# A change to a kernel

A Trainium2 kernel in raw Bass. Each change is traced through the code before it is run; then its result is given, and at the end why.

## The inputs

The reference program's inputs, by name, type and shape:

~~~text
x: float32 [32, 512, 640]
ctx_2048: float32 [32, 77, 1024]
L0_xattn_to_q_w: float32 [640, 640]
L0_xattn_to_k_w: float32 [1024, 640]
L0_xattn_to_v_w: float32 [1024, 640]
L0_xattn_to_k_object_w: float32 [1024, 640]
L0_xattn_to_v_object_w: float32 [1024, 640]
L0_xattn_to_k_others_w: float32 [1024, 640]
L0_xattn_to_v_others_w: float32 [1024, 640]
L0_xattn_to_k_ip_w: float32 [1024, 640]
L0_xattn_to_v_ip_w: float32 [1024, 640]
L0_xattn_to_out_w: float32 [640, 640]
L0_xattn_to_out_b: float32 [640]
~~~

## The kernel

This version passes the check below.

~~~python
import concourse.bass as bass
from concourse import mybir
from contextlib import ExitStack
F32, F32R = mybir.dt.float32, mybir.dt.float32r
ALU = mybir.AluOpType
ACT = mybir.ActivationFunctionType
AX = mybir.AxisListType
B, S, C = 32, 512, 640
N_TXT, CA = 77, 1024
HD = 32
P = 128
CC = C // P
KC = CA // P
QT = S // P
HG = P // HD
GK = HG * N_TXT
SQ = 32
KB = -(-N_TXT // SQ)
ROW = (HG - 1) * N_TXT + KB * SQ + 1
CQ = C // (P // SQ)
CK = CA // (P // SQ)
SCALE = HD ** -0.5
TOK = B * N_TXT
HALF = C // 2
DMA = 16
TB = 256
BLOCKS = -(-TOK // TB)
LAST = TOK - (BLOCKS - 1) * TB
WSLOTS = 8
BANKS = 8
OUTS = 4
CTILES = TB // P
def orders(*steps):
    return [[(word[0], int(word[1:] or 0)) for word in step.split()] for step in steps]
TENSOR = orders("S Q0 Q1 Q2 Q3 Q4 P3 V",
                "S Q0 Q1 Q2 Q3 Q4 P4 V",
                "S Q0 Q1 Q2 Q3 Q4 O0 V",
                "S Q0 Q1 Q2 Q3 Q4 O1 V",
                "S O2 Q0 Q1 Q2 Q3 Q4 V")
SCALAR = orders("S0 S1 S2 S3 D3 V",
                "S0 S1 S2 S3 V",
                "S0 S1 S2 S3 V",
                "S0 S1 S2 S3 E0 X0 X1 X2 X3 X4 V",
                "S0 S1 S2 S3 E1 E2 V")
VECTOR = orders("M W Z0 R0 Q R1 T0 Z1 R2 T1 R3 T2 Z2 T3 P3",
                "M W Z3 R0 Q R1 T0 Y0 R2 T1 R3 T2 Y1 T3 P4",
                "M W Z4 R0 Q R1 T0 Y2 R2 T1 R3 T2 Y3 T3 O0",
                "M W Y4 R0 Q R1 T0 R2 T1 R3 T2 T3 X0 X1 O1",
                "M X2 X3 X4 W R0 R1 T0 O2 R2 T1 Q R3 T2 T3")
POOL = orders(*["N0 N1 N2 N3"] * CC)
XT = 3
def tokens_of(j):
    return LAST if j == BLOCKS - 1 else TB
def cross_attention(nc, x, ctx, wq, wk, wv, wo, bias, out):
    k_scratch = nc.dram_tensor("k_scratch", (C, TOK), F32, kind="Internal").ap()
    v_scratch = nc.dram_tensor("v_scratch", (TOK, C), F32, kind="Internal").ap()
    p_scratch = nc.dram_tensor("p_scratch", (2, KB, P, HG * P), F32, kind="Internal").ap()
    with ExitStack() as stack:
        def sbuf(name, shape, dtype=F32):
            return stack.enter_context(nc.sbuf_tensor(name, shape, dtype))
        kept = {
            "x_raw": sbuf("x_raw", [P, 2, S // SQ, CQ]),
            "wq": sbuf("wq_split", [P, 2, CC, C], F32R),
            "wo": sbuf("wo_split", [P, 2, CC, C], F32R),
        }
        x_loaded = stack.enter_context(nc.semaphore("x_loaded"))
        x_v = x.rearrange("b (n q) (i c) -> b i q n c", q=SQ, i=P // SQ)
        out_v = out.rearrange("b (n q) (i c) -> b i q n c", q=SQ, i=P // SQ)
        project_context(nc, ctx, wq, wk, wv, wo, kept, k_scratch, v_scratch, x_v, x_loaded)
        attend(nc, x_v, bias, out_v, kept, k_scratch, v_scratch, p_scratch, x_loaded)
def project_context(nc, ctx, wq, wk, wv, wo, kept, k_scratch, v_scratch, x_v, x_loaded):
    with ExitStack() as stack:
        def sbuf(name, shape, dtype=F32):
            return stack.enter_context(nc.sbuf_tensor(name, shape, dtype))
        def sem(name):
            return stack.enter_context(nc.semaphore(name))
        I = P // SQ
        wq_s, wo_s = kept["wq"], kept["wo"]
        stage = kept["x_raw"][:, :, :, :].rearrange("p a n c -> p (a n c)").rearrange("p (w c) -> p w c", c=C)
        wk_s = sbuf("wk_split", [P, 2, KC, C], F32R)
        wv_s = sbuf("wv_split", [P, 2, KC, C], F32R)
        ctx_raw = sbuf("ctx_raw", [P, 2, TB // SQ, CK])
        ctx_turned = sbuf("ctx_turned", [P, 2, 2, TB])
        ctx_t = [sbuf(f"ctx_t{i}", [P, 2, KC, TB], F32R) for i in range(2)]
        kv_out = sbuf("kv_out", [P, OUTS, HALF])
        bank = [stack.enter_context(nc.psum_tensor(f"p1_bank{i}", [P, 512], F32)) for i in range(BANKS)]
        LOADS = ([(wk, k, 2) for k in range(0, KC, 2)] + [(wv, k, 2) for k in range(0, KC, 2)]
                 + [(wq, 0, 2), (wq, 2, 2), (wq, 4, 1)] + [(wo, 0, 2), (wo, 2, 2), (wo, 4, 1)])
        CHUNKS = [(load, dram, k0 + k) for load, (dram, k0, count) in enumerate(LOADS) for k in range(count)]
        WK, WV, WQ, WO = (range(a, b) for a, b in
                          ((0, KC), (KC, 2 * KC), (2 * KC, 2 * KC + CC), (2 * KC + CC, 2 * KC + 2 * CC)))
        SPLIT_INTO = [wk_s] * KC + [wv_s] * KC + [wq_s] * CC + [wo_s] * CC
        def staged(n):
            chunk = stage[:, n % WSLOTS, :]
            return chunk.rearrange("p (i k s) -> p k i s", i=I, s=SQ) if n in WO else chunk
        def split_part(n, part):
            chunk = SPLIT_INTO[n][:, part, CHUNKS[n][2], :]
            return chunk.rearrange("p (k i s) -> p k i s", i=I, s=SQ) if n in WO else chunk
        w_loaded = [sem(f"w_loaded{i}") for i in range(len(LOADS))]
        w_high, w_split = sem("w_high"), sem("w_split")
        first_loaded = [sem(f"first_loaded{i}") for i in range(2)]
        c_loaded = [sem(f"c_loaded{i}") for i in range(2)]
        t_turned, t_high, t_split = sem("t_turned"), sem("t_high"), sem("t_split")
        unit_done, unit_copied = sem("unit_done"), sem("unit_copied")
        unit_stored = [sem(f"unit_stored{i}") for i in range(OUTS)]
        ctx_v = ctx.rearrange("(n q) (i c) -> i q n c", q=SQ, i=I)
        TU = KC // 2
        VU = CTILES * 2
        def v_units(j):
            return [(t0, min(P, tokens_of(j) - t0), hf) for t0 in range(0, tokens_of(j), P) for hf in range(2)]
        def first_unit(kind, j):
            if j < 2:
                return CC * j if kind == "K" else 2 * CC + VU * j
            return (CC + VU) * j + (CC if kind == "V" else 0)
        block = stack.enter_context(nc.Block())
        @block.sync
        def _(sp):
            def load_block(j):
                if j >= 2:
                    sp.wait_ge(t_turned, TU * (j - 1))
                n0, n1 = j * TB // SQ, (j * TB + tokens_of(j)) // SQ
                for i in range(I):
                    sp.dma_start(ctx_raw[i * SQ:(i + 1) * SQ, j % 2, 0:n1 - n0, :], ctx_v[i][:, n0:n1, :])\
                      .then_inc(c_loaded[j % 2], DMA)
            def load_weights(which):
                for load in which:
                    dram, k0, count = LOADS[load]
                    n = CHUNKS.index((load, dram, k0))
                    if n + count > WSLOTS:
                        sp.wait_ge(w_split, n + count - WSLOTS)
                    w0 = n % WSLOTS
                    if dram is wo:
                        for w in range(count):
                            sp.dma_start(stage[:, (n + w) % WSLOTS, :], wo[(k0 + w) * P:(k0 + w + 1) * P, :])\
                              .then_inc(w_loaded[load], DMA)
                    else:
                        rows = dram.rearrange("(i k s) c -> i s k c", i=I, s=SQ)
                        for i in range(I):
                            sp.dma_start(stage[i * SQ:(i + 1) * SQ, w0:w0 + count, :], rows[i][:, k0:k0 + count, :])\
                              .then_inc(w_loaded[load], DMA)
            def load_first_half(half):
                c0 = half * CK // 2
                for i in range(I):
                    sp.dma_start(ctx_raw[i * SQ:(i + 1) * SQ, 0, :, c0:c0 + CK // 2],
                                 ctx_v[i][:, 0:TB // SQ, c0:c0 + CK // 2]).then_inc(first_loaded[half], DMA)
            load_first_half(0)
            load_weights(range(0, 2))
            load_first_half(1)
            load_weights(range(2, 4))
            load_block(1)
            load_weights(range(4, 8))
            load_block(2)
            load_weights(range(8, 11))
            load_block(3)
            load_weights(range(11, 14))
            load_block(4)
            sp.wait_ge(w_split, len(CHUNKS))
            for i in range(I):
                sp.dma_start(kept["x_raw"][i * SQ:(i + 1) * SQ, 0, :, :], x_v[0][i]).then_inc(x_loaded, DMA)
            for j in range(5, BLOCKS):
                load_block(j)
        @block.gpsimd
        def _(pool):
            def store_keys(j):
                tokens = tokens_of(j)
                for m in range(CC):
                    n = first_unit("K", j) + m
                    pool.wait_ge(unit_copied, n + 1)
                    pool.dma_start(k_scratch[m * P:(m + 1) * P, bass.ds(j * TB, tokens)],
                                   kv_out[:, n % OUTS, 0:tokens]).then_inc(unit_stored[n % OUTS], DMA)
            def store_values(j):
                for u, (t0, rows, hf) in enumerate(v_units(j)):
                    n = first_unit("V", j) + u
                    pool.wait_ge(unit_copied, n + 1)
                    pool.dma_start(v_scratch[bass.ds(j * TB + t0, rows), hf * HALF:(hf + 1) * HALF],
                                   kv_out[0:rows, n % OUTS, :]).then_inc(unit_stored[n % OUTS], DMA)
            store_keys(0)
            store_keys(1)
            store_values(0)
            store_values(1)
            for j in range(2, BLOCKS):
                store_keys(j)
                store_values(j)
            for i in range(OUTS):
                pool.wait_ge(unit_stored[i], DMA * len(range(i, (CC + VU) * BLOCKS, OUTS)))
        @block.scalar
        def _(act):
            def split_weights(which):
                for n in which:
                    load, dram, _ = CHUNKS[n]
                    act.wait_ge(w_loaded[load], DMA * (LOADS[load][2] if dram is wo else I))
                    nc.scalar.activation(split_part(n, 0), staged(n),
                                         ACT.Copy).then_inc(w_high, 1)
            def context_high(j, u):
                tokens = tokens_of(j)
                if j >= 2:
                    act.wait_ge(unit_done, first_unit("V", j - 2) + VU)
                act.wait_ge(t_turned, TU * j + u + 1)
                nc.scalar.activation(ctx_t[j % 2][:, 0, 2 * u:2 * u + 2, 0:tokens],
                                     ctx_turned[:, u % 2, :, 0:tokens], ACT.Copy).then_inc(t_high, 1)
            def keys_out(j, m):
                n, tokens = first_unit("K", j) + m, tokens_of(j)
                act.wait_ge(unit_done, n + 1)
                if n >= OUTS:
                    act.wait_ge(unit_stored[n % OUTS], DMA * (n // OUTS))
                nc.scalar.activation(kv_out[:, n % OUTS, 0:tokens], bank[n % BANKS][:, 0:tokens],
                                     ACT.Copy, scale=SCALE).then_inc(unit_copied, 1)
            def values_out(j):
                for u, (_, rows, _) in enumerate(v_units(j)):
                    n = first_unit("V", j) + u
                    act.wait_ge(unit_done, n + 1)
                    act.wait_ge(unit_stored[n % OUTS], DMA * (n // OUTS))
                    nc.scalar.activation(kv_out[0:rows, n % OUTS, :], bank[n % BANKS][0:rows, 0:HALF],
                                         ACT.Copy).then_inc(unit_copied, 1)
            for u in range(TU):
                context_high(0, u)
                split_weights(WK[2 * u:2 * u + 2])
            for u in range(TU):
                context_high(1, u)
            for m in range(CC - 1):
                keys_out(0, m)
            split_weights(WV[0:4])
            keys_out(0, CC - 1)
            split_weights(WV[4:8])
            for m in range(CC):
                keys_out(1, m)
            values_out(0)
            for u in range(TU):
                context_high(2, u)
            values_out(1)
            for j in range(2, BLOCKS):
                for m in range(CC):
                    keys_out(j, m)
                    if m < TU and j < BLOCKS - 1:
                        context_high(j + 1, m)
                    if j == 2:
                        split_weights(WQ[m:m + 1])
                    if j == 3:
                        split_weights(WO[m:m + 1])
                values_out(j)
        @block.vector
        def _(dve):
            def split_weights(which):
                for n in which:
                    dve.wait_ge(w_high, n + 1)
                    nc.vector.tensor_tensor(split_part(n, 1), staged(n), split_part(n, 0).bitcast(F32),
                                            ALU.subtract).then_inc(w_split, 1)
            def turn_context(j, u):
                n = tokens_of(j) // SQ
                if j == 0 and u % (TU // 2) == 0:
                    dve.wait_ge(first_loaded[u // (TU // 2)], DMA * I)
                if j > 0 and u == 0:
                    dve.wait_ge(c_loaded[j % 2], DMA * I * ((j + 1) // 2))
                if TU * j + u >= 2:
                    dve.wait_ge(t_split, TU * j + u - 1)
                blocks_in = ctx_raw[:, j % 2, 0:n, 2 * u * SQ:2 * (u + 1) * SQ]
                nc.vector.transpose(ctx_turned[:, u % 2, :, 0:n * SQ].rearrange("p k (n q) -> p k n q", q=SQ),
                                    blocks_in.rearrange("p n (k q) -> p k n q", q=SQ)).then_inc(t_turned, 1)
            def context_low(j, u):
                tokens = tokens_of(j)
                dve.wait_ge(t_high, TU * j + u + 1)
                nc.vector.tensor_tensor(ctx_t[j % 2][:, 1, 2 * u:2 * u + 2, 0:tokens],
                                        ctx_turned[:, u % 2, :, 0:tokens],
                                        ctx_t[j % 2][:, 0, 2 * u:2 * u + 2, 0:tokens].bitcast(F32),
                                        ALU.subtract).then_inc(t_split, 1)
            def next_context(j):
                turn_context(j, 0)
                for u in range(TU):
                    if u + 1 < TU:
                        turn_context(j, u + 1)
                    context_low(j, u)
            for u in range(TU):
                turn_context(0, u)
                context_low(0, u)
                split_weights(WK[2 * u:2 * u + 2])
            next_context(1)
            split_weights(WV)
            next_context(2)
            for j in range(2, BLOCKS):
                for m in range(CC):
                    if m < TU and j < BLOCKS - 1:
                        turn_context(j + 1, m)
                        context_low(j + 1, m)
                    if j == 2:
                        split_weights(WQ[m:m + 1])
                    if j == 3:
                        split_weights(WO[m:m + 1])
        @block.tensor
        def _(pe):
            PASSES = ((0, 0), (1, 0), (0, 1))
            def clear_bank(n):
                if n >= BANKS:
                    pe.wait_ge(unit_copied, n - BANKS + 1)
            def keys_part(j, m, k):
                tokens, n = tokens_of(j), first_unit("K", j) + m
                if k == 0:
                    clear_bank(n)
                if m == 0 and k % 2 == 0:
                    pe.wait_ge(t_split, TU * j + k // 2 + 1)
                for i, (a, b) in enumerate(PASSES):
                    last = nc.tensor.matmul(bank[n % BANKS][:, 0:tokens], wk_s[:, a, k, m * P:(m + 1) * P],
                                            ctx_t[j % 2][:, b, k, 0:tokens], start=k == 0 and i == 0,
                                            stop=k == KC - 1 and i == 2)
                if k == KC - 1:
                    last.then_inc(unit_done, 1)
            def keys(j):
                for m in range(CC):
                    for k in range(KC):
                        keys_part(j, m, k)
            def values(j):
                units = v_units(j)
                if j == 0:
                    pe.wait_ge(w_split, WV[-1] + 1)
                for u, (t0, rows, hf) in enumerate(units):
                    n = first_unit("V", j) + u
                    clear_bank(n)
                    for k in range(KC):
                        for i, (a, b) in enumerate(PASSES):
                            last = nc.tensor.matmul(bank[n % BANKS][0:rows, 0:HALF],
                                                    ctx_t[j % 2][:, a, k, t0:t0 + rows],
                                                    wv_s[:, b, k, hf * HALF:(hf + 1) * HALF],
                                                    start=k == 0 and i == 0, stop=k == KC - 1 and i == 2)
                    last.then_inc(unit_done, 1)
            for k in range(KC):
                pe.wait_ge(w_split, k + 1)
                for m in range(CC):
                    keys_part(0, m, k)
            keys(1)
            values(0)
            values(1)
            for j in range(2, BLOCKS):
                keys(j)
                values(j)
def attend(nc, x_v, bias, out_v, kept, k_scratch, v_scratch, p_scratch, x_loaded):
    with ExitStack() as stack:
        def sbuf(name, shape, dtype=F32):
            return stack.enter_context(nc.sbuf_tensor(name, shape, dtype))
        def sem(name):
            return stack.enter_context(nc.semaphore(name))
        x_raw, wq_s, wo_s = kept["x_raw"], kept["wq"], kept["wo"]
        x_blocks = x_raw[:, 0, :, :]
        x_turned = [x_raw[:, 1, :, :].rearrange("p n c -> p (n c)").rearrange("p (c s) -> p c s", s=S)]
        x_turned += [sbuf(f"x_turned{i}", [P, CC, S]) for i in range(1, XT)]
        out_blocks = sbuf("out_blocks", [P, S // SQ, CQ])
        x_t = sbuf("x_t", [P, 2, CC, S], F32R)
        o_t = [sbuf(f"o_t{i}", [P, 2, CC, S], F32R) for i in range(2)]
        q_t = [sbuf(f"q_t{i}", [P, S]) for i in range(2)]
        turned = [sbuf(f"turned{i}", [P, KB, HG, QT, SQ]) for i in range(2)]
        probs_t = [sbuf(f"probs_t{i}", [N_TXT, P // SQ, HG, P]) for i in range(2)]
        v_sb = sbuf("v_sb", [N_TXT, CC, P])
        probs = sbuf("probs", [P, QT, ROW])
        negmax = sbuf("negmax", [P, 2, QT, HG])
        sums = sbuf("sums", [P, 2, QT, HG])
        rsum = sbuf("rsum", [P, 2, QT, HG])
        k_sb = [sbuf(f"k_sb{i}", [P, CC, N_TXT]) for i in range(2)]
        bias_t = sbuf("bias_t", [P, CC])
        bank = [stack.enter_context(nc.psum_tensor(f"p2_bank{i}", [P, 512], F32)) for i in range(4)]
        s_bank = stack.enter_context(nc.psum_tensor("p2_scores", [P, HG, 512], F32))
        q_bank, pv_bank, fill_bank = bank[0], bank[1], bank[2:4]
        bias_loaded = sem("bias_loaded")
        k_loaded = [sem(f"k_loaded{i}") for i in range(2)]
        v_loaded = [sem(f"v_loaded{i}") for i in range(CC)]
        scores_clear, s_done, max_ready, exp_done = sem("scores_clear"), sem("s_done"), sem("max_ready"), sem("exp_done")
        rsum_ready, probs_ready = sem("rsum_ready"), sem("probs_ready")
        probs_zero, probs_turned, pv_done = sem("probs_zero"), sem("probs_turned"), sem("pv_done")
        probs_written = [sem(f"probs_written{i}") for i in range(2)]
        probs_read = [sem(f"probs_read{i}") for i in range(2)]
        q_done, q_ready = sem("q_done"), sem("q_ready")
        ot_high, ot_ready = sem("ot_high"), sem("ot_ready")
        xt_turned, xt_high, xt_ready = sem("xt_turned"), sem("xt_high"), sem("xt_ready")
        out_done, out_added, out_turned, out_stored = (sem("out_done"), sem("out_added"), sem("out_turned"),
                                                       sem("out_stored"))
        def heads_of(t):
            return probs[:, t, 0:GK].rearrange("p (h k) -> p h k", k=N_TXT)
        def tiles_of(columns):
            return columns.rearrange("p (t i q) -> p t i q", t=QT, q=SQ)
        def rows_of(columns):
            return columns.rearrange("p (i t q) -> p t i q", t=QT, q=SQ)
        def squares_of(t):
            whole = probs[:, t, :]
            return bass.AP(whole.tensor, whole.offset, [whole.ap[0], [N_TXT, HG], [SQ, KB], [1, SQ]])
        TILES = CC * QT
        def batches(body):
            for b in range(B):
                body(b, b % 2, min(b, 2), b == B - 1)
        def steps(order, b, parity, age, last):
            for g in range(CC):
                for kind, k in order[g]:
                    left_out = (kind == "O" and age == 0 or kind in "PZ" and age < 2 or kind in "XY" and last
                                or kind == "V" and age == 0 and g < 2 or kind == "W" and age == 0 and g < 3
                                or kind == "Q" and last and g == CC - 1)
                    if not left_out:
                        yield g, (parity + g) % 2, kind, k
        def before(b, g, parity, lag):
            return (b, g - lag, parity) if g >= lag else (b - 1, CC - lag + g, 1 - parity)
        def after(b, g):
            return (b, g + 1) if g < CC - 1 else (b + 1, 0)
        block = stack.enter_context(nc.Block())
        @block.sync
        def _(sp):
            def load_k(b, parity):
                sp.dma_start(k_sb[parity][:, :, :],
                             k_scratch[:, bass.ds(b * N_TXT, N_TXT)].rearrange("(g p) t -> p g t", p=P))\
                  .then_inc(k_loaded[parity], DMA)
            def load_v(b, g):
                sp.dma_start(v_sb[:, g, :], v_scratch[bass.ds(b * N_TXT, N_TXT), g * P:(g + 1) * P])\
                  .then_inc(v_loaded[g], DMA)
            def store_out(b, i):
                sp.wait_ge(out_turned, CC * (b + 1))
                sp.dma_start(out_v[b][i], out_blocks[i * SQ:(i + 1) * SQ, :, :]).then_inc(out_stored, DMA)
            def write_probs(n, slot):
                sp.wait_ge(probs_turned, QT * (n + 1))
                sp.dma_start(p_scratch[slot].rearrange("k p c -> p k c"),
                             turned[slot][:, :, :, :, :].rearrange("p k h t q -> p k (h t q)"))\
                  .then_inc(probs_written[slot], DMA)
            def read_probs(n, slot):
                sp.wait_ge(probs_written[slot], DMA // 2 * (n - slot) + DMA)
                for k in range(KB):
                    rows = min(SQ, N_TXT - k * SQ)
                    sp.dma_start(probs_t[slot][k * SQ:k * SQ + rows, :, :, :].rearrange("p i h c -> p i (h c)"),
                                 p_scratch[slot, k].rearrange("(i p) c -> p i c", p=SQ)[0:rows])\
                      .then_inc(probs_read[slot], DMA)
            for i in range(P // SQ):
                sp.dma_start(bias_t[i * SQ:(i + 1) * SQ, :], bias.rearrange("(i k s) -> i s k", i=P // SQ, s=SQ)[i],
                             allow_slow_non_contiguous=True)\
                  .then_inc(bias_loaded, DMA)
            load_k(0, 0)
            for g in range(CC):
                load_v(0, g)
            def body(b, parity, age, last):
                for g in range(CC):
                    n, slot = CC * b + g, (parity + g) % 2
                    if n > 2:
                        sp.wait_ge(pv_done, n - 2)
                        if n + 2 < CC * B:
                            load_v(*divmod(n + 2, CC))
                    if not (age == 0 and g == 0):
                        read_probs(n - 1, 1 - slot)
                    if g in (2, 3) and age > 1:
                        store_out(b - 2, 2 * g - 4)
                        store_out(b - 2, 2 * g - 3)
                    if g == 0 and not last:
                        if age > 0:
                            sp.wait_ge(s_done, CC * b)
                        load_k(b + 1, 1 - parity)
                    write_probs(n, slot)
            batches(body)
            sp.wait_ge(pv_done, CC * B - 2)
            read_probs(CC * B - 1, (CC * B - 1) % 2)
            for b in (B - 2, B - 1):
                for i in range(P // SQ):
                    store_out(b, i)
            sp.wait_ge(out_stored, DMA * (P // SQ) * B)
        @block.gpsimd
        def _(pool):
            nc.gpsimd.memset(probs[:, :, GK:ROW], 0.0).then_inc(probs_zero, 1)
            def normalise(b, g, slot, t):
                pool.wait_ge(rsum_ready, TILES * b + QT * g + t + 1)
                nc.gpsimd.tensor_tensor(heads_of(t), heads_of(t),
                                        rsum[:, slot, t, :].unsqueeze(2).to_broadcast([P, HG, N_TXT]),
                                        ALU.mult).then_inc(probs_ready, 1)
            def body(b, parity, age, last):
                for g, slot, kind, k in steps(POOL, b, parity, age, last):
                    normalise(b, g, slot, k)
            batches(body)
        @block.scalar
        def _(act):
            def load_x(b, i):
                act.wait_ge(xt_turned, CC * b)
                act.dma_start(x_blocks[i * SQ:(i + 1) * SQ, :, :], x_v[b][i]).then_inc(x_loaded, DMA)
            def exps(b, g, slot, t):
                if t == 0:
                    act.wait_ge(max_ready, CC * b + g + 1)
                if not (isinstance(b, int) and CC * b + g == 0):
                    act.wait_ge(probs_turned, TILES * b + QT * (g - 1) + t + 1)
                for h in range(HG):
                    last = nc.scalar.activation(heads_of(t)[:, h, :], s_bank[:, h, t * N_TXT:(t + 1) * N_TXT],
                                                ACT.Exp, bias=negmax[:, slot, t, h:h + 1],
                                                accum_out=sums[:, slot, t, h:h + 1])
                last.then_inc(exp_done, 1)
            def ot_high_part(b, g, parity):
                act.wait_ge(pv_done, CC * b + g + 1)
                nc.scalar.activation(o_t[parity][:, 0, g, :], pv_bank[:, :], ACT.Copy).then_inc(ot_high, 1)
            def xt_high_part(b, c):
                act.wait_ge(xt_turned, CC * b + c + 1)
                if not (isinstance(b, int) and b == 0):
                    act.wait_ge(q_done, CC * b)
                nc.scalar.activation(x_t[:, 0, c, :], x_turned[b % XT][:, c, :], ACT.Copy).then_inc(xt_high, 1)
            for c in range(CC):
                xt_high_part(0, c)
            for i in range(P // SQ):
                load_x(1, i)
            def body(b, parity, age, last):
                for g, slot, kind, k in steps(SCALAR, b, parity, age, last):
                    if kind == "S":
                        exps(b, g, slot, k)
                    elif kind == "V":
                        ot_high_part(*before(b, g, parity, 2))
                    elif kind == "X":
                        xt_high_part(b + 1, k)
                    elif kind == "D" and 0 < b < B - 1:
                        load_x(b + 1, k)
                    elif kind == "E" and b + 2 < B:
                        load_x(b + 2, k)
            batches(body)
            for g in (CC - 2, CC - 1):
                ot_high_part(B - 1, g, (B - 1) % 2)
        @block.vector
        def _(dve):
            def maxima(b, g, slot):
                dve.wait_ge(s_done, CC * b + g + 1)
                nc.vector.tensor_reduce(negmax[:, slot, :, :],
                                        s_bank[:, :, 0:QT * N_TXT].rearrange("p h (t k) -> p t h k", k=N_TXT),
                                        AX.X, ALU.max, negate=True).then_inc(max_ready, 1)
            def reciprocals(b, g, slot, t):
                dve.wait_ge(exp_done, TILES * b + QT * g + t + 1)
                nc.vector.reciprocal(rsum[:, slot, t, :], sums[:, slot, t, :]).then_inc(rsum_ready, 1)
            def turn_probs(b, g, slot, t):
                n = CC * b + g
                if isinstance(n, int) and n == 0 and t == 0:
                    dve.wait_ge(probs_zero, 1)
                dve.wait_ge(probs_ready, TILES * b + QT * g + t + 1)
                if t == 0 and not (isinstance(n, int) and n < 2):
                    dve.wait_ge(probs_written[slot], DMA // 2 * (n - slot))
                nc.vector.transpose(turned[slot][:, :, :, t, :].rearrange("p k h q -> p h k q"),
                                    squares_of(t)).then_inc(probs_turned, 1)
            def copy_q(n, slot):
                dve.wait_ge(q_done, n + 1)
                if not (isinstance(n, int) and n < 2):
                    dve.wait_ge(s_done, n - 1)
                nc.vector.tensor_copy(tiles_of(q_t[slot][:, :]), rows_of(q_bank[:, :])).then_inc(q_ready, 1)
            def ot_low_part(b, g, parity):
                dve.wait_ge(ot_high, CC * b + g + 1)
                nc.vector.tensor_tensor(o_t[parity][:, 1, g, :], pv_bank[:, :], o_t[parity][:, 0, g, :].bitcast(F32),
                                        ALU.subtract).then_inc(ot_ready, 1)
            def turn_x(b, c):
                if c == 0:
                    dve.wait_ge(x_loaded, DMA * (P // SQ) * (b + 1))
                nc.vector.transpose(x_turned[b % XT][:, c, :].rearrange("p (n q) -> p n q", q=SQ),
                                    x_blocks[:, :, c * SQ:(c + 1) * SQ]).then_inc(xt_turned, 1)
            def xt_low_part(b, c):
                dve.wait_ge(xt_high, CC * b + c + 1)
                nc.vector.tensor_tensor(x_t[:, 1, c, :], x_turned[b % XT][:, c, :], x_t[:, 0, c, :].bitcast(F32),
                                        ALU.subtract).then_inc(xt_ready, 1)
            def add_output(b, k):
                n = CC * b + k
                if n == 0:
                    dve.wait_ge(bias_loaded, DMA * (P // SQ))
                dve.wait_ge(out_done, n + 1)
                tile = x_turned[b % XT][:, k, :]
                nc.vector.scalar_tensor_tensor(tile, fill_bank[n % 2][:, :], bias_t[:, k:k + 1], tile,
                                               ALU.add, ALU.add).then_inc(out_added, 1)
            def turn_output(b, k):
                dve.wait_ge(out_added, CC * b + k + 1)
                if b > 0:
                    dve.wait_ge(out_stored, DMA * (P // SQ) * b)
                nc.vector.transpose(out_blocks[:, :, k * SQ:(k + 1) * SQ],
                                    x_turned[b % XT][:, k, :].rearrange("p (n q) -> p n q", q=SQ))\
                  .then_inc(out_turned, 1)
            for c in range(CC):
                turn_x(0, c)
            for c in range(CC):
                xt_low_part(0, c)
            copy_q(0, 0)
            def body(b, parity, age, last):
                for g, slot, kind, k in steps(VECTOR, b, parity, age, last):
                    if kind == "M":
                        maxima(b, g, slot)
                    elif kind == "R":
                        reciprocals(b, g, slot, k)
                    elif kind == "T":
                        turn_probs(b, g, slot, k)
                    elif kind == "W":
                        ot_low_part(*before(b, g, parity, 3))
                    elif kind == "Q":
                        copy_q(CC * b + g + 1, 1 - slot)
                    elif kind == "X":
                        xt_low_part(b + 1, k)
                    elif kind == "Y":
                        turn_x(b + 1, k)
                    elif kind == "O":
                        add_output(b - 1, k)
                    elif kind == "P":
                        add_output(b - 2, k)
                    elif kind == "Z":
                        turn_output(b - 2, k)
            batches(body)
            ot_low_part(B - 1, CC - 3, (B - 1) % 2)
            for k in range(3):
                turn_output(B - 2, k)
            add_output(B - 2, 3)
            turn_output(B - 2, 3)
            ot_low_part(B - 1, CC - 2, (B - 1) % 2)
            add_output(B - 2, 4)
            turn_output(B - 2, 4)
            ot_low_part(B - 1, CC - 1, (B - 1) % 2)
            for k in range(CC):
                add_output(B - 1, k)
                turn_output(B - 1, k)
        @block.tensor
        def _(pe):
            PASSES = ((0, 0), (1, 0), (0, 1))
            def project_q(b, g, c):
                if g == 0:
                    pe.wait_ge(xt_ready, CC * b + c + 1)
                if c == 0 and not (isinstance(b, int) and CC * b + g == 0):
                    pe.wait_ge(q_ready, CC * b + g)
                for i, (w, a) in enumerate(PASSES):
                    last = nc.tensor.matmul(q_bank[:, :], wq_s[:, w, c, g * P:(g + 1) * P], x_t[:, a, c, :],
                                            start=c == 0 and i == 0, stop=c == CC - 1 and i == 2)
                if c == CC - 1:
                    last.then_inc(q_done, 1)
            def scores(b, g, slot, parity):
                if g == 0:
                    pe.wait_ge(k_loaded[parity], DMA // 2 * (b - parity) + DMA)
                if not (isinstance(b, int) and CC * b + g == 0):
                    pe.wait_ge(exp_done, TILES * b + QT * g)
                pe.wait_ge(q_ready, CC * b + g + 1)
                pe.sem_inc(scores_clear, 1)
                for t in range(QT):
                    for h in range(HG):
                        rows = slice(h * HD, (h + 1) * HD)
                        last = nc.tensor.matmul(s_bank[:, h, t * N_TXT:(t + 1) * N_TXT],
                                                q_t[slot][rows, t * P:(t + 1) * P], k_sb[parity][rows, g, :],
                                                start=True, stop=True)
                last.then_inc(s_done, 1)
            def sum_values(b, g, slot):
                n = CC * b + g
                pe.wait_ge(v_loaded[g], DMA * (b + 1))
                if not (isinstance(b, int) and n == 0):
                    pe.wait_ge(ot_ready, n)
                pe.wait_ge(probs_read[slot], DMA * KB // 2 * (n - slot) + DMA * KB)
                for h in range(HG):
                    last = nc.tensor.matmul(pv_bank[h * HD:(h + 1) * HD, :], v_sb[:, g, h * HD:(h + 1) * HD],
                                            probs_t[slot][:, :, h, :], start=True, stop=True)
                last.then_inc(pv_done, 1)
            def project_out(b, k, parity):
                n = CC * b + k
                if n >= 2:
                    pe.wait_ge(out_added, n - 1)
                for c in range(CC):
                    if k == 0 and c in (0, CC - 1):
                        pe.wait_ge(ot_ready, CC * b + (CC - 1 if c == 0 else CC))
                    for i, (o, w) in enumerate(PASSES):
                        last = nc.tensor.matmul(fill_bank[n % 2][:, :], wo_s[:, w, c, k * P:(k + 1) * P],
                                                o_t[parity][:, o, c, :], start=c == 0 and i == 0,
                                                stop=c == CC - 1 and i == 2)
                last.then_inc(out_done, 1)
            for c in range(CC):
                project_q(0, 0, c)
            def body(b, parity, age, last):
                for g, slot, kind, k in steps(TENSOR, b, parity, age, last):
                    if kind == "S":
                        scores(b, g, slot, parity)
                    elif kind == "Q":
                        project_q(*after(b, g), k)
                    elif kind == "V":
                        sum_values(*before(b, g, parity, 2)[:2], slot)
                    elif kind == "O":
                        project_out(b - 1, k, 1 - parity)
                    elif kind == "P":
                        project_out(b - 2, k, parity)
            batches(body)
            sum_values(B - 1, CC - 2, (CC * B - 2) % 2)
            project_out(B - 2, 3, (B - 2) % 2)
            sum_values(B - 1, CC - 1, (CC * B - 1) % 2)
            project_out(B - 2, 4, (B - 2) % 2)
            for k in range(CC):
                project_out(B - 1, k, (B - 1) % 2)
_INS = ["x", "ctx_2048", "L0_xattn_to_q_w", "L0_xattn_to_k_w", "L0_xattn_to_v_w", "L0_xattn_to_out_w",
        "L0_xattn_to_out_b"]
def kernel(**inputs):
    import numpy as np
    import concourse.bacc as bacc
    from concourse.bass_utils import run_bass_kernel_spmd
    nc = bacc.Bacc("TRN2", target_bir_lowering=False, num_devices=1)
    arrays = {f"in_{n}": np.ascontiguousarray(inputs[n]) for n in _INS}
    arrays["in_ctx_2048"] = arrays["in_ctx_2048"].reshape(TOK, CA)
    x, ctx, wq, wk, wv, wo, bias = (
        nc.dram_tensor(f"in_{n}", arrays[f"in_{n}"].shape, F32, kind="ExternalInput").ap() for n in _INS)
    out = nc.dram_tensor("out", (B, S, C), F32, kind="ExternalOutput").ap()
    cross_attention(nc, x, ctx, wq, wk, wv, wo, bias, out)
    r = run_bass_kernel_spmd(nc, [arrays], core_ids=[0])
    return r.results[0]["out"]
~~~

## The check

Each version is built for the chip and then run in the instruction-level simulator with its race detector on. The run must end, and the outputs must be finite and agree with the reference within bounds. A version can fail by a data race, a semaphore race, a deadlock, NaN or inf, wrong values, a read of memory that it has not written, or a refusal by the build. The simulator fills memory that was never written with NaN and refuses most reads of bytes that still belong to an earlier tile. The race detector takes semaphore waits and drains, with what follows from them, as order. Queue order serves between TensorE's matmuls and transposes, except in the row-tile case below; on another engine it does not order a compute instruction's write after an earlier compute instruction's read, whatever the distance. It also counts as data races, when nothing orders them, two engines on one PSUM bank and 32-partition quadrant, reads included; two matmuls from different row tiles of one tiling mode into one bank and quadrant; and two Pool instructions in which different Q7 cores both read or both write the same 16 partitions, the cores being counted from each operand's start partition. A wait on an engine's compute instruction covers its earlier compute instructions. Most reads of SBUF or PSUM bytes last written under another tensor's name are refused, padding included.

## Change 1, to the kernel above

~~~diff
--- before.py
+++ after.py
@@ -365,7 +365,7 @@
         probs_zero, probs_turned, pv_done = sem("probs_zero"), sem("probs_turned"), sem("pv_done")
         probs_written = [sem(f"probs_written{i}") for i in range(2)]
         probs_read = [sem(f"probs_read{i}") for i in range(2)]
-        q_done, q_ready = sem("q_done"), sem("q_ready")
+        q_done, q_ready, q_half = sem("q_done"), sem("q_ready"), sem("q_half")
         ot_high, ot_ready = sem("ot_high"), sem("ot_ready")
         xt_turned, xt_high, xt_ready = sem("xt_turned"), sem("xt_high"), sem("xt_ready")
         out_done, out_added, out_turned, out_stored = (sem("out_done"), sem("out_added"), sem("out_turned"),
@@ -528,7 +528,10 @@
                 dve.wait_ge(q_done, n + 1)
                 if not (isinstance(n, int) and n < 2):
                     dve.wait_ge(s_done, n - 1)
-                nc.vector.tensor_copy(tiles_of(q_t[slot][:, :]), rows_of(q_bank[:, :])).then_inc(q_ready, 1)
+                halves = [slice(0, QT // 2), slice(QT // 2, QT)] if n % CC == 0 and n > 0 else [slice(0, QT)]
+                for part in halves:
+                    nc.vector.tensor_copy(tiles_of(q_t[slot][:, :])[:, part], rows_of(q_bank[:, :])[:, part])\
+                      .then_inc(q_ready if part is halves[-1] else q_half, 1)
             def ot_low_part(b, g, parity):
                 dve.wait_ge(ot_high, CC * b + g + 1)
                 nc.vector.tensor_tensor(o_t[parity][:, 1, g, :], pv_bank[:, :], o_t[parity][:, 0, g, :].bitcast(F32),
@@ -615,9 +618,16 @@
                     pe.wait_ge(k_loaded[parity], DMA // 2 * (b - parity) + DMA)
                 if not (isinstance(b, int) and CC * b + g == 0):
                     pe.wait_ge(exp_done, TILES * b + QT * g)
-                pe.wait_ge(q_ready, CC * b + g + 1)
+                in_halves = g == 0 and b > 0
+                if in_halves:
+                    pe.wait_ge(q_half, b)
+                else:
+                    pe.wait_ge(q_ready, CC * b + g + 1)
                 pe.sem_inc(scores_clear, 1)
                 for t in range(QT):
+                    if in_halves and t == QT // 2:
+                        pe.wait_ge(q_ready, CC * b + 1)
+                        pe.sem_inc(scores_clear, 1)
                     for h in range(HG):
                         rows = slice(h * HD, (h + 1) * HD)
                         last = nc.tensor.matmul(s_bank[:, h, t * N_TXT:(t + 1) * N_TXT],
~~~

### Trace

1. The diff, hunk by hunk.
 - Semaphore line: adds `q_half` beside `q_done` and `q_ready`.
 - `copy_q`: when `n % CC == 0 and n > 0`, the copy `q_bank` -> `q_t[slot]` becomes two copies, over t in 0:2 and 2:4. The first increments `q_half`, the second `q_ready`. Other n keep one copy.
 - `scores`: for `g == 0 and b > 0` the opening wait is `q_half >= b` instead of `q_ready >= CC*b+1`. At t = 2 there is a wait `q_ready >= CC*b+1` and a second `sem_inc(scores_clear, 1)`.

2. The new semaphore. Its only incrementer is VectorE and its only waiter TensorE. The attend phase allocates roughly forty semaphores, against the 256 on the core in the Trainium skill's overview page, of which some are reserved. No shortage arises.

3. Which n are split, and does the waiter agree? `Q` calls `copy_q(CC * b + g + 1, 1 - slot)`. A multiple of 5 arises only at g = 4, giving n = 5, 10, ..., 155; g = 4 of the last batch is left out by `kind == "Q" and last and g == CC - 1`. n = 0 comes from `copy_q(0, 0)` with `halves` = one slice, so it increments `q_ready` alone. The waiter uses halves for b = 1..31 at n = 5b, the same set. After n = 5b has been half copied `q_half` is b: 1 at n = 5, 16 at n = 80, 31 at n = 155. The wait `q_half >= b` matches.

4. Does `q_ready` still count one per n? `part is halves[-1]`: with one slice it is true; with two distinct slice objects it is false, then true. So n = 5 leaves `q_ready` at 6, n = 80 at 81, n = 155 at 156. `project_q` waiting `CC * b + g` and later `scores` waiting `CC * b + g + 1` keep their meaning.

5. Do the two halves cover the right columns? `tiles_of` is `p (t i q) -> p t i q` with steps t 128, i 32, q 1, so part 0:2 writes `q_t` columns 0..255 and part 2:4 writes 256..511. `rows_of` is `p (i t q) -> p t i q` with steps t 32, i 128, q 1, so part 0:2 reads bank columns i*128 + 0..63, and part 2:4 reads i*128 + 64..127. Together they cover the 512 columns. Shapes are [128, 2, 4, 32] on both sides, fp32, one PSUM input, SBUF output, start partition 0: legal for VectorE. Indexing fewer dims than the AP has occurs also in `[0:rows]` of `read_probs`.

6. Does TensorE read any column not yet copied? The matmul reads `q_t[slot][rows, t * P:(t + 1) * P]`. For t = 0, 1 that is columns 0..255, written by the first copy, whose completion increments `q_half`. For t = 2, 3 it is 256..511, after `q_ready >= CC*b+1`, carried by the second copy. For b = 1: slot is 1, and the copy at g = 4 of batch 0 has slot 0, hence `1 - slot` = 1. For b = 16: slot 0, and n = 80 is even. The buffers agree. The second copy's writes run beside the first matmuls, on disjoint bytes.

7. Can a row tile slip past the new wait? Matmuls for h = 0..3 use partitions 32h..32h+31, four row tiles. Whether a wait that only the h = 0 matmul carried would also guard h = 1 on the chip is a doubt. The code follows each wait with `pe.sem_inc(scores_clear, 1)`, a TensorE sequencer step that precedes all matmuls of the half. The Trainium skill's PSUM page separates sequencer-only semaphore operations from dispatched engine instructions and warns that a trailing one is no completion signal. Here it is used only to hold issue, and nothing waits on `scores_clear`, so its extra 31 increments meet no wait.

8. Is there a PSUM bank conflict with the second copy still reading `q_bank`? The first-half matmuls write `s_bank[:, h, ...]`; each h is 512 fp32, one bank of 2 KiB, so banks differ from `q_bank`. Row tile h writes only bank h, before and after t = 2. The next writer of `q_bank` is `Q0` of g = 0, `project_q(b, 1, 0)`, which waits `q_ready >= CC*b+1`, the second copy. That closes it.

9. Did the removed early `q_ready` wait protect something else? `s_bank` is overwritten by t = 0: its previous readers are `maxima` and the exps of the preceding group. `exp_done >= TILES*b + QT*g` stays; at b = 1 it is 20, all exps of batch 0, and those exps follow `max_ready`, so the maxima read is covered. `k_sb[parity]` has its own `k_loaded` wait. Nothing hung on the removed wait alone.

10. Write after read on `q_t[slot]`: at n = 5 `s_done >= 4` means scores 0..3 finished, including n = 3, the last user of slot 1. The wait stands before the loop, so both copies follow it. For the next user of the slot, `copy_q(7)` waits `s_done >= 6`; `s_done` rides on the last matmul of n = 5, after both halves. The two adjacent copies touch disjoint outputs and only read the bank, so no VectorE order between them is needed.

11. Semaphore race on `q_half`: could the increment to b+1 meet the wait for b? That increment comes from n = 5(b+1), after `q_done >= 5(b+1)+1`, whose matmuls TensorE issues well after scores (b, 0). The wait for b therefore precedes it. All increments come from VectorE, in its queue order.

12. Deadlock: the first half waits for something earlier than before. The wait at t = 2 is for a VectorE copy directly behind the first, with no wait between them. `copy_q(5b)` needs `q_done` and `s_done >= 5b-1`, both earlier on TensorE than scores (b, 0). No cycle is formed.

13. Weighing: no fault was found. The riskiest access is the t = 2 read of `q_t` columns 256.. by four row tiles, closed by `pe.wait_ge(q_ready, CC * b + 1)` with the `sem_inc` after it; the concurrent `q_bank` read is closed by `project_q`'s own wait. The forecast is a pass.

Verdict before the run: it passes the check (chance of passing: 93 in 100).

### Result

The version passed the check. It also gave the right result on a Trainium2 chip.

## Why change 1 passed

A near version failed with a data race:

~~~text
PsumBankConflict: PSUM bank conflict (core 0): DVE READ(p2_bank0) and the earlier Activation READ(p2_bank0) both use PSUM bank 0, partitions 0-31, and nothing orders them: the earlier instruction is Activation instruction #256 and engine DVE is only synchronized with Activation instructions through #249.
Prior Instruction I-6352 : ACT Activation wait:S[q_done]>=6 out=[dt.float32@q_t1_set+256:[[512, 128], [1, 256]]] in=[dt.float32@p2_bank0_set+64:[[512, 128], [32, 2], [128, 4], [1, 32]], 0, 1, 0] func=ActivationFunctionType.Copy  update:S[q_half]++1
[cut]
~~~

From that version to this one (the hunks that bear on the fault; 2 others are left out):

~~~diff
--- before.py
+++ after.py
@@ -42,5 +42,5 @@
                 "S0 S1 S2 S3 V",
                 "S0 S1 S2 S3 E0 X0 X1 X2 X3 X4 V",
-                "S0 S1 S2 S3 E1 E2 H V")
+                "S0 S1 S2 S3 E1 E2 V")
 VECTOR = orders("M W Z0 R0 Q R1 T0 Z1 R2 T1 R3 T2 Z2 T3 P3",
                 "M W Z3 R0 Q R1 T0 Y0 R2 T1 R3 T2 Y1 T3 P4",
@@ -479,8 +479,4 @@
                                                 accum_out=sums[:, slot, t, h:h + 1])
                 last.then_inc(exp_done, 1)
-            def copy_half_q(b):
-                act.wait_ge(q_done, CC * b + 1)
-                nc.scalar.activation(tiles_of(q_t[b % 2][:, :])[:, QT // 2:], rows_of(q_bank[:, :])[:, QT // 2:],
-                                     ACT.Copy).then_inc(q_half, 1)
             def ot_high_part(b, g, parity):
                 act.wait_ge(pv_done, CC * b + g + 1)
@@ -503,6 +499,4 @@
                     elif kind == "X":
                         xt_high_part(b + 1, k)
-                    elif kind == "H":
-                        copy_half_q(b + 1)
                     elif kind == "D" and 0 < b < B - 1:
                         load_x(b + 1, k)
@@ -535,7 +529,8 @@
                 if not (isinstance(n, int) and n < 2):
                     dve.wait_ge(s_done, n - 1)
-                tiles = slice(0, QT // 2 if n % CC == 0 and n > 0 else QT)
-                nc.vector.tensor_copy(tiles_of(q_t[slot][:, :])[:, tiles],
-                                      rows_of(q_bank[:, :])[:, tiles]).then_inc(q_ready, 1)
+                halves = [slice(0, QT // 2), slice(QT // 2, QT)] if n % CC == 0 and n > 0 else [slice(0, QT)]
+                for part in halves:
+                    nc.vector.tensor_copy(tiles_of(q_t[slot][:, :])[:, part], rows_of(q_bank[:, :])[:, part])\
+                      .then_inc(q_ready if part is halves[-1] else q_half, 1)
             def ot_low_part(b, g, parity):
                 dve.wait_ge(ot_high, CC * b + g + 1)
~~~

The rule, from the skill's PSUM page and in agreement with the message, is that two engines may not use one PSUM bank and 32-partition quadrant at once, two reads included. `q_bank` is `bank[0]`. The change lets scores start while half of that bank is still being read, so the copy is where it could most easily have broken.

Here both halves go through `nc.vector.tensor_copy`, so one engine reads the bank. Its other user, TensorE, writes it again only in `project_q`, whose `q_ready >= CC * b + g` (6 at b = 1, g = 1) is met by the second half. Scores before that write only `s_bank`. The t = 2, 3 matmuls read `q_t` columns 256..511 only after `pe.wait_ge(q_ready, CC * b + 1)`.

The near version gave columns 256 on to ScalarE in `copy_half_q`. Its printed instruction matches: `wait:S[q_done]>=6`, output `q_t1_set+256`, input `p2_bank0_set+64`, `update:S[q_half]++1`; the 6 is CC * 1 + 1, so it is the call `copy_half_q(1)` made at b = 0. The DVE partner is not printed; likely it is `copy_q` for n = 5, which waits for the same `q_done` and had no wait on the ScalarE copy. Reading different columns did not help.

The trace in hindsight. Step 8 decided it, with step 6 for the score reads: the bank's next writer waits for the second half, and the late columns have their own wait. One false count: step 2 says the attend phase allocates "roughly forty semaphores"; `attend` creates 33, or 34 with `x_loaded`, so its conclusion stands. The remaining numbers recount correctly: 31 split copies, `q_half` ending at 31, `q_ready` at 156 after n = 155. The result does not settle step 7's doubt, since the code avoids that form: the second wait followed by `pe.sem_inc(scores_clear, 1)` was accepted as order before the row-tile matmuls, and the chip gave right values. No step rests on left-out lines.

To carry over. When a copy out of a PSUM bank is split so that a consumer can start early, check which engine runs each half: halves on two engines that use one 32-partition quadrant of the bank need an order even for reads of different columns, and the bank's next writer must wait for the last half.
